# A change to a kernel

A Trainium2 kernel in raw Bass. Each change is traced through the code before it is run; then its result is given, and at the end why.

## The inputs

From the reference program:

~~~python
kernel_name = 'mk_decoder_preln_d1_seqx_r4_11f102'
~~~

The reference program's inputs, by name, type and shape:

~~~text
x: float32 [32, 256, 256]
ctx_1024: float32 [32, 256, 256]
L0_attn_ln1_w: float32 [256]
L0_attn_ln1_b: float32 [256]
L0_attn_ln2_w: float32 [256]
L0_attn_ln2_b: float32 [256]
L0_attn_att_tmk: float32 [1, 1, 256]
L0_attn_att_tmv: float32 [1, 1, 256]
L0_attn_att_tmr: float32 [1, 1, 256]
L0_attn_time_decay: float32 [256]
L0_attn_time_first: float32 [256]
L0_attn_Wk: float32 [256, 256]
L0_attn_Wv: float32 [256, 256]
L0_attn_Wr: float32 [256, 256]
L0_attn_Wo: float32 [256, 256]
L0_attn_ffn_tmk: float32 [1, 1, 256]
L0_attn_ffn_tmr: float32 [1, 1, 256]
L0_attn_Wkey: float32 [1024, 256]
L0_attn_Wrec: float32 [256, 256]
L0_attn_Wval: float32 [256, 1024]
L0_ffn_U1: float32 [256, 64]
L0_ffn_V1: float32 [64, 1024]
L0_ffn_b1: float32 [1024]
L0_ffn_U2: float32 [1024, 64]
L0_ffn_V2: float32 [64, 256]
L0_ffn_b2: float32 [256]
~~~

## The kernel

This version passes the check below. Parts that the changes do not touch are left out, as marked.

~~~python
from contextlib import ExitStack
import concourse.bass as bass
from concourse import mybir
ALU = mybir.AluOpType
ACT = mybir.ActivationFunctionType
AX = mybir.AxisListType
F32 = mybir.dt.float32
P = 128
C = 256
CH = C // P
T = 256
SEQ = 2
W = SEQ * T
TT = W // P
NH, HD = 16, 16
FF = 1024
FT = FF // P
# ... lines 18 to 24 left out
HB = 4
NB = NH // HB
# ... lines 27 to 32 stand in the diff
        parts.append(("rect", i, at))
        at += HB * (HB * i) * HD
    for r in range(HB):
        parts.append(("row", r, at))
        at += NB * (r + 1) * HD
    return parts, at
def value_parts():
    parts, at = [], 0
    for i in range(NB):
        keys = HB * (i + 1)
# ... lines 43 to 45 left out
def build(nc, x, ctx, vecs, b2, wk, wv, wr, wo, wkey, wrec, wval, u1, v1, u2, v2, out):
# ... lines 47 to 53 left out
    with ExitStack() as stack:
        def sb(name, shape):
            return stack.enter_context(nc.sbuf_tensor(name, shape, F32))
        def sem(name):
            return stack.enter_context(nc.semaphore(name))
        vec = sb("vec", [P, B1_AT + FT])
# ... lines 60 to 67 left out
        w_v2 = sb("w_v2", [P, C])
        ident = sb("ident", [P, P])
        decay = sb("decay", [P, CH])
        decay_row = sb("decay_row", [P, CH, T])
        ceil_col = sb("ceil_col", [P, CH])
# ... lines 73 to 75 left out
        def col(name, f):
            at = VECS.index(name) * CH + f
# ... lines 78 to 85 stand in the diff
        num = sb("num", [P, CH, W])
        x1 = [sb(f"x1_{p}", [P, TT, C]) for p in range(2)]
        n2 = sb("n2", [P, TT, C])
        n4 = n2
        gate_rec = sb("gate_rec", [P, TT, C])
        hidden = sb("hidden", [P, FT, W])
        x2 = [sb(f"x2_{p}", [P, TT, C]) for p in range(2)]
        q = sb("q", [P, TT, C])
        kv_ctx = [sb(f"kv_ctx{p}", [P, TT, C]) for p in range(2)]
        v_dh = sb("v_dh", [P, TT, HD, NH])
        prod = [sb(f"prod{s}", [P, max(S_SIZE, V_SIZE)]) for s in range(3)]
        score = sb("score", [P, TT * NH, NH])
# ... lines 98 to 113 stand in the diff
        bank = [psum[:, n, :] for n in range(8)]
        TR1_BANK = [2, 3]
        K_BANK = [0, 1]
# ... lines 117 to 119 left out
        TR2_BANK = [6, 7]
# ... lines 121 to 127 left out
        Y_BANK = [0, 1]
        x_added = sem("x_added")
# ... lines 130 to 145 stand in the diff
        xk2_done, xr2_done = sem("xk2_done"), sem("xr2_done")
        n4T_done = sem("n4T_done")
        k_mm, v_mm, r_mm = sem("k_mm"), sem("v_mm"), sem("r_mm")
        r_gate = sem("r_gate")
        pp_done, rise_done = sem("pp_done"), sem("rise_done")
        split_done, ceil_done = sem("split_done"), sem("ceil_done")
        e1_exp, e2_exp, rr_exp = sem("e1_exp"), sem("e2_exp"), sem("rr_exp")
        e2v_done, rv_done, num_done, den_done = sem("e2v_done"), sem("rv_done"), sem("num_done"), sem("den_done")
        aa_done, bb_done = sem("aa_done"), sem("bb_done")
        den_ln, den_inv = sem("den_ln"), sem("den_inv")
        gnum_done, rwkv_done = sem("gnum_done"), sem("rwkv_done")
        wo_mm, x1_done = sem("wo_mm"), sem("x1_done")
        rec_mm, key_mm, val_mm = sem("rec_mm"), sem("key_mm"), sem("val_mm")
        rec_gate, relu_done, square_done = sem("rec_gate"), sem("relu_done"), sem("square_done")
        gated_done, x2_done = sem("gated_done"), sem("x2_done")
        s_prod, v_prod, s_sum, v_sum = sem("s_prod"), sem("v_prod"), sem("s_sum"), sem("v_sum")
        top_done, shift_done, prob_done = sem("top_done"), sem("shift_done"), sem("prob_done")
        mass_done, inv_done, v_dh_done = sem("mass_done"), sem("inv_done"), sem("v_dh_done")
        o_norm, x3_done = sem("o_norm"), sem("x3_done")
        u1_mm, v1_mm, down_mm, v2_mm = sem("u1_mm"), sem("v1_mm"), sem("down_mm"), sem("v2_mm")
        pT_done, qT_done, gelu_done = sem("pT_done"), sem("qT_done"), sem("gelu_done")
        y_done = sem("y_done")
        block = stack.enter_context(nc.Block())
        def upto(g, per, k=None):
            return per * g + (per if k is None else k)
        def some(g):
            return not isinstance(g, int) or g > 0
        def drive(eng, fill, step, drain, enter=None):
# ... lines 174 to 179 left out
                step(i + 1, (LOOP[0] + 1) % 2, lambda lag: True)
            for i in range(LOOP[1], LAST):
# ... lines 182 to 189 stand in the diff
            return t[:, SEQ * f:SEQ * f + SEQ, 0:T]
        def pair(t, s):
            return t[:, 2 * s:2 * s + 2, :].rearrange("p t c -> p (t c)")
        x_g = x.rearrange("(g s) (h p) c -> g p (s h) c", s=SEQ, p=P)
        ctx_g = ctx.rearrange("(g s) (h p) c -> g p (s h) c", s=SEQ, p=P)
        out_g = out.rearrange("(g s) (h p) c -> g p (s h) c", s=SEQ, p=P)
        @block.sync
        def _(sp):
            sp.dma_start(vec[:, :], vecs).then_inc(vec_loaded, 16)
# ... lines 199 to 211 left out
            def load_x(g):
                if some(g):
                    sp.wait_ge(n1_done, upto(g - 1, 1))
                    sp.dma_start(x_in[:, :, :], x_g[g]).then_inc(x_loaded, 16)
            def load_ctx(g, par):
# ... lines 217 to 220 left out
                sp.dma_start(kv_ctx[par][:, :, :], ctx_g[g]).then_inc(ctx_loaded, 16)
            def store_out(g, par):
                sp.wait_ge(y_done, upto(g, 2))
                sp.dma_start(out_g[g], x3[par][:, :, :]).then_inc(out_stored, 16)
# ... lines 225 to 234 left out
        def _(pool):
# ... lines 236 to 239 left out
            pool.memset(score[:, :, :], MASKED * float(HD) ** 0.5)
# ... lines 241 to 248 stand in the diff
            pool.memset(eps_col[:, :], EPS).then_inc(const_done, 1)
            pool.wait_ge(const_done, 1)
            def score_products(g, par, t, slot):
                if t == 0:
                    pool.wait_ge(ctx_loaded, 16 * (g + 1))
                    pool.wait_ge(q_done, upto(g, 1))
                qh = q[:, t, :].rearrange("p (h d) -> p h d", h=NH)
                kh = kv_ctx[par][:, t, :].rearrange("p (h d) -> p h d", h=NH)
                qb = q[:, t, :].rearrange("p (b r d) -> p b r d", b=NB, r=HB)
                kb = kv_ctx[par][:, t, :].rearrange("p (b r d) -> p b r d", b=NB, r=HB)
                for kind, n, at in S_PARTS:
# ... lines 260 to 269 left out
                    ins = pool.tensor_tensor(o, a, b, ALU.mult)
                ins.then_inc(s_prod, 1)
# ... lines 272 to 280 left out
            def value_products(g, t, slot):
# ... lines 282 to 286 left out
                for n, keys, at in V_PARTS:
                    shape = [P, HB, HD, keys]
                    o = prod[slot][:, at:at + HB * HD * keys].rearrange("p (a d b) -> p a d b", a=HB, d=HD)
                    ins = pool.tensor_tensor(
                        o, ph[:, HB * n:HB * n + HB, 0:keys].unsqueeze(2).to_broadcast(shape),
                        vh[:, :, 0:keys].unsqueeze(1).to_broadcast(shape), ALU.mult)
                ins.then_inc(v_prod, 1)
            def add_x(g, par):
                pool.wait_ge(n2_done, upto(g, 1))
# ... lines 296 to 298 left out
                pool.dma_start(x1[par][:, :, :], x_g[g], accum_op=ALU.add).then_inc(x_added, 16)
# ... lines 300 to 367 left out
        def _(act):
# ... lines 369 to 374 left out
            act.wait_ge(vec_loaded, 16)
# ... lines 376 to 409 stand in the diff
                    act.wait_ge(x1_done, upto(g - 2, 2))
                normalise(1, g, n1[par], x_in, n1_done)
            def normalise_2(g, par):
                normalise(2, g, n2, x1[par], n2_done)
            def normalise_3(g, par):
                if some(g):
                    act.wait_ge(s_prod, upto(g - 1, 4))
# ... lines 417 to 454 stand in the diff
            def split_rise(g, f):
                act.wait_ge(rise_done, upto(g, 2, f + 1))
                if some(g):
                    act.wait_ge(bb_done, upto(g - 1, 2, f + 1))
                    act.wait_ge(e2v_done, upto(g - 1, 2, f + 1))
                act.activation(bank[K_BANK[f]], rr[:, f, :], ACT.Relu)
                act.activation(e2[:, f, :], rr[:, f, :], ACT.Relu, scale=-1.0).then_inc(split_done, 1)
            def below_ceiling(g, f):
                act.wait_ge(split_done, upto(g, 2, f + 1))
                act.activation(rr[:, f, :], rr[:, f, :], ACT.Relu, bias=ceil_col[:, f:f + 1], scale=-1.0)\
                    .then_inc(ceil_done, 1)
            def exp_e2(g, f):
                act.wait_ge(split_done, upto(g, 2, f + 1))
                act.activation(e2[:, f, :], e2[:, f, :], ACT.Exp, scale=-1.0).then_inc(e2_exp, 1)
            def exp_e1(g, f):
                act.wait_ge(split_done, upto(g, 2, f + 1))
                act.activation(bank[K_BANK[f]], bank[K_BANK[f]], ACT.Exp, scale=-1.0).then_inc(e1_exp, 1)
# ... lines 472 to 475 left out
            def ln_den(g, f):
                act.wait_ge(den_done, upto(g, 2, f + 1))
                act.activation(rr[:, f, :], rr[:, f, :], ACT.Ln, scale=2.0).then_inc(den_ln, 1)
            def inverse_den(g, f):
                act.wait_ge(den_ln, upto(g, 2, f + 1))
                act.activation(rr[:, f, :], rr[:, f, :], ACT.Exp, scale=-1.0).then_inc(den_inv, 1)
            def gate_of_rec(g, s):
# ... lines 483 to 485 left out
                act.activation(pair(gate_rec, s), bank[REC_BANK[s]], ACT.Tanh, scale=0.5).then_inc(rec_gate, 1)
            def relu(g, j):
                act.wait_ge(key_mm, upto(g, 8, j + 1))
                act.activation(hidden[:, j, :], bank[KEY_BANK[j]], ACT.Relu).then_inc(relu_done, 1)
# ... lines 490 to 492 left out
            def values_by_dim(g, par):
# ... lines 494 to 496 left out
                act.activation(v_dh[:, :, :, :], kv_ctx[par][:, :, :].rearrange("p t (h d) -> p t d h", h=NH),
                               ACT.Copy).then_inc(v_dh_done, 1)
# ... lines 499 to 503 left out
            def copy_n4T(g, f):
# ... lines 505 to 507 left out
                act.activation(n4T[:, f, :], bank[TR4_BANK[f]], ACT.Copy).then_inc(n4T_done, 1)
# ... lines 509 to 513 left out
            def both_halves(j):
                lo, hi = LOW_BANK[j // 2], HIGH_BANK[j // 2]
                at = (W // 2) * (j % 2)
# ... lines 517 to 520 left out
            def gelu(g, j):
                act.wait_ge(v1_mm, upto(g, 4, j // 2 + 1))
                act.activation(seqs(hidden, j), both_halves(j), ACT.Gelu_apprx_tanh,
                               bias=vec[:, B1_AT + j:B1_AT + j + 1]).then_inc(gelu_done, 1)
# ... lines 525 to 529 left out
            def step(i, p, on):
# ... lines 531 to 582 left out
                if on(3):
# ... lines 584 to 588 left out
                    square(i - 3, 5)
# ... lines 590 to 616 stand in the diff
                if on(2):
# ... lines 618 to 663 left out
                if on(4):
                    if on(3):
                        act.wait_ge(tr2_mm, upto(i - 3, 2))
# ... lines 667 to 689 left out
                if on(2):
                    if on(4):
                        act.wait_ge(tr4_mm, upto(i - 4, 2))
                    elif on(3):
                        act.wait_ge(tr2_mm, upto(i - 3, 2))
# ... lines 695 to 697 left out
                    gate_of_r(i - 1, 1)
# ... lines 699 to 717 stand in the diff
                        act.wait_ge(val_mm, upto(i - 3, 9, 2))
# ... lines 719 to 735 left out
                if on(4):
# ... lines 737 to 739 left out
                    elif on(5):
# ... lines 741 to 749 stand in the diff
                        act.wait_ge(val_mm, upto(i - 3, 9, 6))
# ... lines 751 to 783 left out
                if on(4):
# ... lines 785 to 791 stand in the diff
        def _(pe):
            pe.wait_ge(ident_done, 2)
            pe.wait_ge(const_done, 1)
            def feature_major(to, f, w, src, done):
                for fi in range(CH):
                    mm = pe.matmul(to[:, :], w[:, fi, P * f:P * f + P], src[:, fi, :],
                                   start=(fi == 0), stop=(fi == CH - 1))
                mm.then_inc(done, 1)
            def token_major(to, s, src, w, done):
# ... lines 801 to 805 left out
                mm.then_inc(done, 1)
            def transposes(to, f, src, done):
                for t in range(TT):
                    mm = pe.transpose(to[:, P * t:P * t + P], src[:, t, P * f:P * f + P], ident[:, :])
                mm.then_inc(done, 1)
            def transpose_1(g, par, f):
                pe.wait_ge(n1_done, upto(g, 1))
                transposes(bank[TR1_BANK[f]], f, n1[par], tr1_mm)
            def project_k(g, f):
                if not some(g):
                    pe.wait_ge(att_w_loaded, 16 * 3)
                pe.wait_ge(xk_done, upto(g, 2))
                feature_major(bank[K_BANK[f]], f, w_k, xk, k_mm)
            def project_v(g, f):
                pe.wait_ge(xv_done, upto(g, 2))
                feature_major(bank[V_BANK[f]], f, w_v, xv, v_mm)
            def project_r(g, f):
                pe.wait_ge(xr_done, upto(g, 2))
# ... lines 824 to 829 left out
            def transpose_2(g, f):
                pe.wait_ge(n2_done, upto(g, 1))
                transposes(bank[TR2_BANK[f]], f, n2, tr2_mm)
            def project_rec(g, s):
                pe.wait_ge(xr2_done, upto(g, 2))
                token_major(bank[REC_BANK[s]], s, xr, w_rec, rec_mm)
            def project_key(g, j):
                pe.wait_ge(xk2_done, upto(g, 2))
# ... lines 838 to 865 left out
            def project_v1(g, jj):
                pe.wait_ge(pT_done, upto(g, 1))
                for j in (2 * jj, 2 * jj + 1):
                    at = (W // 2) * (j % 2)
# ... lines 870 to 894 left out
            def step(i, p, on):
# ... lines 896 to 967 left out
                if on(1):
# ... lines 969 to 973 left out
                        pe.wait_ge(rv_done, upto(i - 2, 2))
# ... lines 975 to 981 stand in the diff
                    project_val_first(i - 3, 1)
# ... lines 983 to 989 left out
                if on(1):
# ... lines 991 to 995 left out
                        pe.wait_ge(gnum_done, upto(i - 2, 2, 1))
# ... lines 997 to 1003 stand in the diff
                    project_val_last(i - 3, 0)
# ... lines 1005 to 1019 left out
                if on(2):
                    if on(3):
                        pe.wait_ge(x2_done, upto(i - 3, 2, 1))
# ... lines 1023 to 1029 stand in the diff
                        pe.wait_ge(gelu_done, upto(i - 5, 8, 6))
                    elif on(2):
                        pe.wait_ge(rv_done, upto(i - 2, 2, 1))
                    project_v(i - 1, 0)
                if on(2):
                    if on(3):
                        pe.wait_ge(x2_done, upto(i - 3, 2))
# ... lines 1037 to 1043 stand in the diff
                        pe.wait_ge(gelu_done, upto(i - 5, 8, 6))
                    elif on(2):
# ... lines 1046 to 1091 left out
                if on(2):
                    if on(2):
                        pe.wait_ge(x1_done, upto(i - 2, 2, 1))
# ... lines 1095 to 1097 left out
                if on(4):
                    if on(1):
                        pe.wait_ge(rv_done, upto(i - 1, 2, 1))
                    elif on(3):
                        pe.wait_ge(relu_done, upto(i - 3, 8, 5))
                    elif on(5):
                        pe.wait_ge(gelu_done, upto(i - 5, 8, 6))
                    if on(4):
                        pe.wait_ge(pT_done, upto(i - 4, 1))
                    elif on(1):
                        pe.wait_ge(rv_done, upto(i - 1, 2))
                    elif on(3):
                        pe.wait_ge(relu_done, upto(i - 3, 8, 6))
                    elif on(5):
                        pe.wait_ge(gelu_done, upto(i - 5, 8, 6))
                    project_v1(i - 4, 0)
                if on(2):
                    if on(2):
                        pe.wait_ge(x1_done, upto(i - 2, 2))
# ... lines 1117 to 1223 left out
        def _(dve):
            dve.wait_ge(decay_exp, 1)
            dve.tensor_scalar(decay[:, :], decay[:, :], -1.0, None, ALU.mult).then_inc(decay_done, 1)
            dve.memset(decay_row[:, :, :], 1.0).then_inc(decay_done, 1)
            dve.wait_ge(decay_done, 2)
            for f in range(CH):
                dve.tensor_scalar(decay_row[:, f, :], decay_row[:, f, :], decay[:, f:f + 1], None, ALU.mult)\
                    .then_inc(decay_done, 1)
            dve.wait_ge(vec_loaded, 16)
            first = VECS.index("time_first") * CH
            dve.tensor_tensor(ceil_col[:, :], vec[:, first:first + CH], decay[:, :], ALU.add).then_inc(decay_done, 1)
            dve.wait_ge(decay_done, 5)
            dve.tensor_scalar(ceil_col[:, :], ceil_col[:, :], -1.0, GAP, ALU.mult, ALU.add).then_inc(decay_done, 1)
# ... lines 1237 to 1244 stand in the diff
                ins.then_inc(stats_read[n], 1)
# ... lines 1246 to 1278 stand in the diff
            def mean_2(g):
                mean_of(2, g, 2)
            def stats_3(g, par, s):
                dve.wait_ge(x2_done, upto(g, 2, s + 1))
                stats_of(3, x2[par], (2 * s, 2 * s + 1))
            def mean_3(g):
                mean_of(3, g, 2)
            def stats_4(g, par, s):
                dve.wait_ge(x3_done, upto(g, 2, s + 1))
# ... lines 1288 to 1313 stand in the diff
                    ins = dve.tensor_tensor_scan(pp[:, SEQ * f + s, 1:T + 1], decay_row[:, f, :],
                                                 bank[K_BANK[f]][:, T * s:T * s + T], START, ALU.add, ALU.max)
                ins.then_inc(pp_done, 1)
            def rise(g, f):
                dve.wait_ge(pp_done, upto(g, 2, f + 1))
                if some(g):
                    dve.wait_ge(rwkv_done, upto(g - 1, 2, f + 1))
                k = by_seq(K_BANK[f])
                dve.scalar_tensor_tensor(out=seqs(rr, f), in0=k, scalar=decay[:, f:f + 1],
                                         in1=before(pp, f), op0=ALU.subtract, op1=ALU.subtract)\
                    .then_inc(rise_done, 1)
            def weigh_token(g, f):
# ... lines 1326 to 1329 left out
                dve.tensor_tensor(num[:, f, :], e2[:, f, :], bank[V_BANK[f]], ALU.mult).then_inc(e2v_done, 1)
            def weigh_bonus(g, f):
# ... lines 1332 to 1334 left out
                dve.tensor_tensor(num[:, f, :], rr[:, f, :], bank[V_BANK[f]], ALU.mult).then_inc(rv_done, 1)
            def scan_bb(g, f):
# ... lines 1337 to 1340 left out
                for s in range(SEQ):
                    cols = slice(T * s, T * s + T)
                    ins = dve.tensor_tensor_scan(bb[:, SEQ * f + s, 1:T + 1], bank[K_BANK[f]][:, cols],
                                                 e2[:, f, cols], 0.0, ALU.mult, ALU.add)
                ins.then_inc(bb_done, 1)
            def scan_aa(g, f):
# ... lines 1347 to 1350 left out
                for s in range(SEQ):
                    cols = slice(T * s, T * s + T)
                    ins = dve.tensor_tensor_scan(aa[:, SEQ * f + s, 1:T + 1], bank[K_BANK[f]][:, cols],
                                                 num[:, f, cols], 0.0, ALU.mult, ALU.add)
                ins.then_inc(aa_done, 1)
            def gate_num(g, f):
                dve.wait_ge(r_gate, upto(g, 2, f + 1))
                dve.wait_ge(num_done, upto(g, 2, f + 1))
                dve.scalar_tensor_tensor(out=num[:, f, :], in0=bank[R_BANK[f]], scalar=1.0,
                                         in1=num[:, f, :], op0=ALU.add, op1=ALU.mult).then_inc(gnum_done, 1)
            def first_residual(g, par, s):
                dve.wait_ge(wo_mm, upto(g, 2, s + 1))
                dve.wait_ge(back_done, upto(g, 1))
                if some(g - 1):
                    dve.wait_ge(x2_done, upto(g - 2, 2, s + 1))
                for t in (2 * s, 2 * s + 1):
                    ins = dve.scalar_tensor_tensor(
# ... lines 1368 to 1370 left out
            def gate_values(g, s):
# ... lines 1372 to 1374 left out
                dve.scalar_tensor_tensor(out=b, in0=pair(gate_rec, s), scalar=1.0, in1=b,
                                         op0=ALU.add, op1=ALU.mult).then_inc(gated_done, 1)
            def second_residual(g, par, s):
                dve.wait_ge(gated_done, upto(g, 2, s + 1))
                dve.wait_ge(x_added, 16 * (g + 1))
                if some(g - 1):
                    dve.wait_ge(x3_done, upto(g - 2, 2, s + 1))
                dve.scalar_tensor_tensor(out=pair(x2[par], s), in0=bank[VAL_BANK[s]], scalar=0.5,
                                         in1=pair(x1[par], s), op0=ALU.mult, op1=ALU.add).then_inc(x2_done, 1)
# ... lines 1384 to 1388 left out
            def sum_scores(g, t, slot):
# ... lines 1390 to 1393 left out
                for kind, n, at in S_PARTS:
# ... lines 1395 to 1400 left out
                    src = prod[slot][:, at:at + m * k * HD].rearrange("p (a b d) -> p a b d", a=m, b=k)
                    ins = dve.tensor_reduce(o, src, AX.X, ALU.add)
                ins.then_inc(s_sum, 1)
            def top_scores(g, s):
# ... lines 1405 to 1408 left out
                dve.tensor_reduce(top[:, rows], score[:, rows, :], AX.X, ALU.max).then_inc(top_done, 1)
            def sum_mass(g, s):
                rows = slice(2 * NH * s, 2 * NH * s + 2 * NH)
                dve.wait_ge(prob_done, upto(g, 2, s + 1))
                dve.tensor_reduce(mass[:, rows], prob[:, rows, :], AX.X, ALU.add).then_inc(mass_done, 1)
            def inverse_mass(g, s):
                rows = slice(2 * NH * s, 2 * NH * s + 2 * NH)
                dve.wait_ge(mass_done, upto(g, 2, s + 1))
                dve.reciprocal(mass[:, rows], mass[:, rows]).then_inc(inv_done, 1)
            def sum_values(g, t, slot):
                dve.wait_ge(v_prod, upto(g, 4, t + 1))
                if t == 0 and some(g):
                    dve.wait_ge(x3_done, upto(g - 1, 2))
                if t == 2:
                    dve.wait_ge(x3_done, upto(g, 2, 1))
# ... lines 1424 to 1434 stand in the diff
                    .then_inc(o_norm, 1)
            def third_residual(g, par, s):
# ... lines 1437 to 1443 stand in the diff
                if s == 0 and some(g):
                    dve.wait_ge(out_stored, 16 * g)
                dve.tensor_tensor(pair(x3[par], s), bank[Y_BANK[s]], pair(x3[par], s), ALU.add).then_inc(y_done, 1)
            def step(i, p, on):
# ... lines 1448 to 1454 left out
                if on(4):
                    third_residual(i - 4, p, 0)
# ... lines 1457 to 1470 stand in the diff
                    scan_pp(i - 1, 0)
# ... lines 1472 to 1483 left out
                    mean_3(i - 3)
                if on(1):
                    scan_pp(i - 1, 1)
                if on(2):
                    first_residual(i - 2, p, 0)
                if on(1):
# ... lines 1490 to 1502 stand in the diff
                    stats_2(i - 2, p, 0)
# ... lines 1504 to 1526 left out
                if on(1):
# ... lines 1528 to 1547 stand in the diff
                    last_residual(i - 4, p, 1)
# ... lines 1549 to 1583 left out
~~~

## The check

Each version is built for the chip and then run in the instruction-level simulator with its race detector on. The run must end, and the outputs must be finite and agree with the reference within bounds. A version can fail by a data race, a semaphore race, a deadlock, NaN or inf, wrong values, a read of memory that it has not written, or a refusal by the build. The simulator fills memory that was never written with NaN and refuses most reads of bytes that still belong to an earlier tile.

## Change 1, to the kernel above

~~~diff
--- before.py
+++ after.py
@@ -27,6 +27,8 @@
 VECS = ["ln1_w", "ln1_b", "ln2_w", "ln2_b", "att_tmk", "att_tmv", "att_tmr", "time_decay",
         "time_first", "ffn_tmk", "ffn_tmr"]
 B1_AT = len(VECS) * CH
+MIXES = [("att_tmk", "ln1"), ("att_tmv", "ln1"), ("att_tmr", "ln1"), ("ffn_tmk", "ln2"), ("ffn_tmr", "ln2")]
+SUM_BANK = 5
 def score_parts():
     parts, at = [], 0
     for i in range(1, NB):
@@ -78,8 +80,8 @@
             return vec[:, at:at + 1]
         x_in = sb("x_in", [P, TT, C])
         n1 = [sb(f"n1_{p}", [P, TT, C]) for p in range(2)]
-        other = sb("other", [P, B1_AT])
-        h1, h2 = (sb(n, [P, CH * SEQ, T + 1]) for n in ("h1", "h2"))
+        now_w, before_w = (sb(n, [P, len(MIXES) * CH]) for n in ("now_w", "before_w"))
+        lone = sb("lone", [P, len(MIXES) * CH, SEQ])
         xk, xv, xr = (sb(n, [P, CH, W]) for n in ("xk", "xv", "xr"))
         pp, aa, bb = (sb(n, [P, CH * SEQ, T + 1]) for n in ("pp", "aa", "bb"))
         e2, rr = (sb(n, [P, CH, W]) for n in ("e2", "rr"))
@@ -98,16 +100,14 @@
         prob = sb("prob", [P, TT * NH, NH])
         top = sb("top", [P, TT * NH])
         mass = sb("mass", [P, TT * NH])
-        o_sum = sb("o_sum", [P, 2 * C])
         x3 = [sb(f"x3_{p}", [P, TT, C]) for p in range(2)]
         n4T = sb("n4T", [P, CH, W])
         pT, qT = (sb(n, [P, W // 2]) for n in ("pT", "qT"))
         stat = {n: sb(f"stat{n}", [P, TT, 6]) for n in (1, 2, 3, 4)}
-        mv = {n: sb(f"mv{n}", [P, TT, 2]) for n in (1, 2, 3, 4)}
+        mv = {n: sb(f"mv{n}", [P, TT, 3]) for n in (1, 2, 3, 4)}
         lnv = {n: sb(f"lnv{n}", [P, TT]) for n in (1, 2, 3, 4)}
-        rstd = {n: sb(f"rstd{n}", [P, TT]) for n in (1, 2, 3, 4)}
         shift = {n: sb(f"shift{n}", [P, TT]) for n in (1, 2, 3, 4)}
-        lnc, ln_ratio = sb("lnc", [P, TT]), sb("ln_ratio", [P, TT])
+        lnc, ratio = sb("lnc", [P, TT]), sb("ratio", [P, TT, 2])
         waited = sb("waited", [P, 4])
         back = [sb(f"back{p}", [P, TT]) for p in range(2)]
         psum = stack.enter_context(nc.psum_tensor("psum", [P, 8, 512], F32))
@@ -130,16 +130,16 @@
         x_loaded, ctx_loaded, out_stored = sem("x_loaded"), sem("ctx_loaded"), sem("out_stored")
         vec_loaded, att_w_loaded, rest_w_loaded = sem("vec_loaded"), sem("att_w_loaded"), sem("rest_w_loaded")
         ident_done, const_done, decay_exp, decay_done = sem("ident_done"), sem("const_done"), sem("decay_exp"), sem("decay_done")
-        other_done, pad_done = sem("other_done"), sem("pad_done")
+        coef_done, minus_done = sem("coef_done"), sem("minus_done")
         stats_read = {n: sem(f"stats_read{n}") for n in (1, 2, 3, 4)}
         mean_var = {n: sem(f"mean_var{n}") for n in (1, 2, 3, 4)}
         ln_done = {n: sem(f"ln_done{n}") for n in (1, 2, 3, 4)}
         rstd_done = {n: sem(f"rstd_done{n}") for n in (1, 2, 3, 4)}
         shift_ready = {n: sem(f"shift_ready{n}") for n in (1, 2, 3, 4)}
-        back_done = sem("back_done")
+        ratio_done, back_done = sem("ratio_done"), sem("back_done")
         n1_done, n2_done, q_done, n4_done = sem("n1_done"), sem("n2_done"), sem("q_done"), sem("n4_done")
+        normalised = {1: n1_done, 2: n2_done, 3: q_done, 4: n4_done}
         tr1_mm, tr2_mm, tr4_mm = sem("tr1_mm"), sem("tr2_mm"), sem("tr4_mm")
-        h1_done, h2_done = sem("h1_done"), sem("h2_done")
         ak_done, av_done, ar_done = sem("ak_done"), sem("av_done"), sem("ar_done")
         gk_done, gr_done = sem("gk_done"), sem("gr_done")
         xk_done, xv_done, xr_done = sem("xk_done"), sem("xv_done"), sem("xr_done")
@@ -182,8 +182,6 @@
                 drain(i, i % 2, lambda lag, i=i: 0 <= i - lag < NG)
         def seqs(t, f):
             return t[:, f, :].rearrange("p (s t) -> p s t", s=SEQ)
-        def now(t, f):
-            return t[:, SEQ * f:SEQ * f + SEQ, 1:T + 1]
         def by_seq(b):
             return psum[:, b, :].rearrange("p (s t) -> p s t", s=SEQ)
         def before(t, f):
@@ -241,8 +239,6 @@
             pool.memset(pp[:, :, 0:1], START)
             pool.memset(aa[:, :, 0:1], 0.0)
             pool.memset(bb[:, :, 0:1], 0.0)
-            pool.memset(h1[:, :, 0:1], 0.0)
-            pool.memset(h2[:, :, 0:1], 0.0)
             pool.memset(ones[:, :], 1.0)
             pool.memset(eps2_col[:, :], EPS * EPS)
             pool.memset(gap_col[:, :], GAP)
@@ -376,34 +372,32 @@
             at = VECS.index("time_decay") * CH
             act.activation(decay[:, :], vec[:, at:at + CH], ACT.Exp).then_inc(decay_exp, 1)
             act.wait_ge(const_done, 1)
+            act.wait_ge(coef_done, 2 * len(MIXES) + 1)
             def variance_ln(n, g):
                 act.wait_ge(mean_var[n], upto(g, 1))
                 act.activation(lnv[n][:, :], mv[n][:, :, 1], ACT.Ln, bias=eps_col[:, :]).then_inc(ln_done[n], 1)
             def rstd_of(n, g):
                 act.wait_ge(ln_done[n], upto(g, 1))
-                if some(g):
-                    act.wait_ge(shift_ready[n], upto(g - 1, 1))
-                act.activation(rstd[n][:, :], lnv[n][:, :], ACT.Exp, scale=-0.5).then_inc(rstd_done[n], 1)
+                act.activation(mv[n][:, :, 1], lnv[n][:, :], ACT.Exp, scale=-0.5).then_inc(rstd_done[n], 1)
             def both_ln(g):
                 act.wait_ge(mean_var[1], upto(g, 1))
-                if some(g):
-                    act.wait_ge(shift_ready[1], upto(g - 1, 1))
                 act.activation(lnv[1][:, :], mv[1][:, :, 1], ACT.Ln, bias=eps_col[:, :])
                 act.activation(lnc[:, :], mv[1][:, :, 1], ACT.Ln, bias=eps2_col[:, :], scale=1.0 + EPS)\
                     .then_inc(ln_done[1], 1)
             def both_rstd(g):
                 act.wait_ge(ln_done[1], upto(g, 1))
-                act.activation(rstd[1][:, :], lnc[:, :], ACT.Exp, scale=-0.5).then_inc(rstd_done[1], 1)
-            def scale_back(g, par):
-                act.wait_ge(shift_ready[1], upto(g, 1))
-                if some(g - 1):
-                    act.wait_ge(x1_done, upto(g - 2, 2))
-                act.activation(back[par][:, :], ln_ratio[:, :], ACT.Exp, scale=0.5).then_inc(back_done, 1)
+                act.activation(mv[1][:, :, 1], lnc[:, :], ACT.Exp, scale=-0.5).then_inc(rstd_done[1], 1)
+            def back_ratio(g):
+                act.wait_ge(ln_done[1], upto(g, 1))
+                if some(g):
+                    act.wait_ge(back_done, upto(g - 1, 1))
+                act.activation(ratio[:, :, 0], lnc[:, :], ACT.Exp, scale=0.5)
+                act.activation(ratio[:, :, 1], lnv[1][:, :], ACT.Exp, scale=-0.5).then_inc(ratio_done, 1)
             def normalise(n, g, dst, src, done):
                 act.wait_ge(shift_ready[n], upto(g, 1))
                 for t in range(TT):
                     ins = act.activation(dst[:, t, :], src[:, t, :], ACT.Identity,
-                                         bias=shift[n][:, t:t + 1], scale=rstd[n][:, t:t + 1])
+                                         bias=shift[n][:, t:t + 1], scale=mv[n][:, t, 1:2])
                 ins.then_inc(done, 1)
             def normalise_1(g, par):
                 if some(g - 1):
@@ -417,38 +411,28 @@
                 normalise(3, g, q, x2[par], q_done)
             def normalise_4(g, par):
                 normalise(4, g, n4, x3[par], n4_done)
-            def affine_1(g, f):
+            def share_before(dst, f, src, m):
+                if f == 0:
+                    act.activation(dst[:, :, :].rearrange("p c (s t) -> p c s t", s=SEQ)[:, :, :, 0],
+                                   lone[:, CH * m:CH * m + CH, :], ACT.Copy)
+                norm = MIXES[m][1]
+                return act.activation(seqs(dst, f)[:, :, 1:T], by_seq(src)[:, :, 0:T - 1], ACT.Identity,
+                                      bias=col(norm + "_b", f), scale=before_w[:, CH * m + f:CH * m + f + 1])
+            def att_before_k(g, f):
                 act.wait_ge(tr1_mm, upto(g, 2, f + 1))
-                if some(g):
-                    act.wait_ge(xk_done, upto(g - 1, 2, f + 1))
-                    act.wait_ge(xv_done, upto(g - 1, 2, f + 1))
-                    act.wait_ge(xr_done, upto(g - 1, 2, f + 1))
-                act.activation(now(h1, f), by_seq(TR1_BANK[f]), ACT.Identity,
-                               bias=col("ln1_b", f), scale=col("ln1_w", f)).then_inc(h1_done, 1)
-            def own_share(dst, f, src, name):
-                return act.activation(seqs(dst, f), now(src, f), ACT.Identity, scale=col(name, f))
-            def att_own_k(g, f):
-                act.wait_ge(h1_done, upto(g, 2, f + 1))
-                own_share(xk, f, h1, "att_tmk").then_inc(ak_done, 1)
-            def att_own_v(g, f):
-                act.wait_ge(h1_done, upto(g, 2, f + 1))
-                own_share(xv, f, h1, "att_tmv").then_inc(av_done, 1)
-            def att_own_r(g, f):
-                act.wait_ge(h1_done, upto(g, 2, f + 1))
-                own_share(xr, f, h1, "att_tmr").then_inc(ar_done, 1)
-            def affine_2(g, f):
+                share_before(xk, f, TR1_BANK[f], 0).then_inc(ak_done, 1)
+            def att_before_v(g, f):
+                act.wait_ge(tr1_mm, upto(g, 2, f + 1))
+                share_before(xv, f, TR1_BANK[f], 1).then_inc(av_done, 1)
+            def att_before_r(g, f):
+                act.wait_ge(tr1_mm, upto(g, 2, f + 1))
+                share_before(xr, f, TR1_BANK[f], 2).then_inc(ar_done, 1)
+            def ffn_before_k(g, f):
                 act.wait_ge(tr2_mm, upto(g, 2, f + 1))
-                if some(g):
-                    act.wait_ge(xk2_done, upto(g - 1, 2, f + 1))
-                    act.wait_ge(xr2_done, upto(g - 1, 2, f + 1))
-                act.activation(now(h2, f), by_seq(TR2_BANK[f]), ACT.Identity,
-                               bias=col("ln2_b", f), scale=col("ln2_w", f)).then_inc(h2_done, 1)
-            def ffn_own_k(g, f):
-                act.wait_ge(h2_done, upto(g, 2, f + 1))
-                own_share(xk, f, h2, "ffn_tmk").then_inc(gk_done, 1)
-            def ffn_own_r(g, f):
-                act.wait_ge(h2_done, upto(g, 2, f + 1))
-                own_share(xr, f, h2, "ffn_tmr").then_inc(gr_done, 1)
+                share_before(xk, f, TR2_BANK[f], 3).then_inc(gk_done, 1)
+            def ffn_before_r(g, f):
+                act.wait_ge(tr2_mm, upto(g, 2, f + 1))
+                share_before(xr, f, TR2_BANK[f], 4).then_inc(gr_done, 1)
             def gate_of_r(g, f):
                 act.wait_ge(r_mm, upto(g, 2, f + 1))
                 act.activation(bank[R_BANK[f]], bank[R_BANK[f]], ACT.Tanh, scale=0.5).then_inc(r_gate, 1)
@@ -590,27 +574,24 @@
                     square(i - 3, 6)
                     square(i - 3, 7)
                 if on(1):
-                    affine_1(i - 1, 0)
-                    affine_1(i - 1, 1)
-                if on(1):
                     if on(3):
                         act.wait_ge(key_mm, upto(i - 3, 8))
                     elif on(2):
                         act.wait_ge(k_mm, upto(i - 2, 2))
-                    att_own_k(i - 1, 0)
+                    att_before_k(i - 1, 0)
                 if on(1):
                     if on(2):
                         act.wait_ge(v_mm, upto(i - 2, 2))
-                    att_own_v(i - 1, 0)
+                    att_before_v(i - 1, 0)
                 if on(1):
                     if on(3):
                         act.wait_ge(rec_mm, upto(i - 3, 2))
                     elif on(2):
                         act.wait_ge(r_mm, upto(i - 2, 2))
-                    att_own_r(i - 1, 0)
-                    att_own_k(i - 1, 1)
-                    att_own_v(i - 1, 1)
-                    att_own_r(i - 1, 1)
+                    att_before_r(i - 1, 0)
+                    att_before_k(i - 1, 1)
+                    att_before_v(i - 1, 1)
+                    att_before_r(i - 1, 1)
                 if on(3):
                     use_table(GELU_SET)
                     gate_of_rec(i - 3, 1)
@@ -699,19 +680,17 @@
                 if on(4):
                     copy_pT(i - 4)
                 if on(2):
-                    affine_2(i - 2, 0)
-                if on(2):
                     if on(1):
                         act.wait_ge(k_mm, upto(i - 1, 2))
                     elif on(3):
                         act.wait_ge(key_mm, upto(i - 3, 8))
-                    ffn_own_k(i - 2, 0)
+                    ffn_before_k(i - 2, 0)
                 if on(2):
                     if on(1):
                         act.wait_ge(r_mm, upto(i - 1, 2))
                     elif on(3):
                         act.wait_ge(rec_mm, upto(i - 3, 2))
-                    ffn_own_r(i - 2, 0)
+                    ffn_before_r(i - 2, 0)
                 if on(4):
                     use_table(GELU_SET)
                     if on(3):
@@ -741,9 +720,8 @@
                         act.wait_ge(down_mm, upto(i - 5, 4, 2))
                     gelu(i - 4, 3)
                 if on(2):
-                    affine_2(i - 2, 1)
-                    ffn_own_k(i - 2, 1)
-                    ffn_own_r(i - 2, 1)
+                    ffn_before_k(i - 2, 1)
+                    ffn_before_r(i - 2, 1)
                 if on(4):
                     use_table(GELU_SET)
                     if on(3):
@@ -785,7 +763,7 @@
                     copy_qT(i - 4)
                 if on(0):
                     use_table(EXP_SET)
-                    scale_back(i, p)
+                    back_ratio(i)
                     normalise_1(i, p)
             drive(act, step, step, step, lambda: use_table(EXP_SET))
         @block.tensor
@@ -975,7 +953,8 @@
                     transpose_1(i - 1, 1 - p, 1)
                 if on(3):
                     if on(3):
-                        pe.wait_ge(h2_done, upto(i - 3, 2, 1))
+                        pe.wait_ge(xk2_done, upto(i - 3, 2, 1))
+                        pe.wait_ge(xr2_done, upto(i - 3, 2, 1))
                     elif on(4):
                         pe.wait_ge(x2_done, upto(i - 4, 2, 1))
                     project_val_first(i - 3, 0)
@@ -997,7 +976,8 @@
                     project_k(i - 1, 0)
                 if on(3):
                     if on(3):
-                        pe.wait_ge(h2_done, upto(i - 3, 2))
+                        pe.wait_ge(xk2_done, upto(i - 3, 2))
+                        pe.wait_ge(xr2_done, upto(i - 3, 2))
                     elif on(4):
                         pe.wait_ge(x2_done, upto(i - 4, 2))
                     project_val(i - 3, 2)
@@ -1023,7 +1003,9 @@
                     project_o(i - 2, 0)
                 if on(1):
                     if on(1):
-                        pe.wait_ge(h1_done, upto(i - 1, 2, 1))
+                        pe.wait_ge(xk_done, upto(i - 1, 2, 1))
+                        pe.wait_ge(xv_done, upto(i - 1, 2, 1))
+                        pe.wait_ge(xr_done, upto(i - 1, 2, 1))
                     elif on(3):
                         pe.wait_ge(relu_done, upto(i - 3, 8, 5))
                     elif on(5):
@@ -1037,7 +1019,9 @@
                     project_o(i - 2, 1)
                 if on(1):
                     if on(1):
-                        pe.wait_ge(h1_done, upto(i - 1, 2))
+                        pe.wait_ge(xk_done, upto(i - 1, 2))
+                        pe.wait_ge(xv_done, upto(i - 1, 2))
+                        pe.wait_ge(xr_done, upto(i - 1, 2))
                     elif on(3):
                         pe.wait_ge(relu_done, upto(i - 3, 8, 6))
                     elif on(5):
@@ -1237,8 +1221,23 @@
             dve.wait_ge(decay_done, 6)
             dve.wait_ge(const_done, 1)
             dve.wait_ge(vec_loaded, 16)
-            dve.tensor_scalar(other[:, :], vec[:, 0:B1_AT], -1.0, 1.0, ALU.mult, ALU.add).then_inc(other_done, 1)
-            dve.wait_ge(other_done, 1)
+            for n in (1, 2, 3, 4):
+                dve.memset(mv[n][:, :, 2:3], -1.0).then_inc(minus_done, 1)
+            def both_cols(name):
+                at = VECS.index(name) * CH
+                return vec[:, at:at + CH]
+            for m, (mix, norm) in enumerate(MIXES):
+                cols = slice(CH * m, CH * m + CH)
+                dve.tensor_tensor(now_w[:, cols], both_cols(mix), both_cols(norm + "_w"), ALU.mult).then_inc(coef_done, 1)
+                dve.tensor_tensor(lone[:, cols, :], both_cols(mix).unsqueeze(2).to_broadcast([P, CH, SEQ]),
+                                  both_cols(norm + "_b").unsqueeze(2).to_broadcast([P, CH, SEQ]), ALU.mult)\
+                    .then_inc(coef_done, 1)
+            dve.wait_ge(coef_done, 2 * len(MIXES))
+            for m, (mix, norm) in enumerate(MIXES):
+                cols = slice(CH * m, CH * m + CH)
+                ins = dve.tensor_tensor(before_w[:, cols], both_cols(norm + "_w"), now_w[:, cols], ALU.subtract)
+            ins.then_inc(coef_done, 1)
+            dve.wait_ge(minus_done, 4)
             def stats_of(n, src, tiles):
                 for t in tiles:
                     ins = dve.bn_stats(stat[n][:, t, :], src[:, t, :])
@@ -1246,33 +1245,32 @@
             def mean_of(n, g, parts=1):
                 dve.wait_ge(stats_read[n], upto(g, parts))
                 if some(g):
-                    dve.wait_ge(ln_done[n], upto(g - 1, 1))
+                    dve.wait_ge(normalised[n], upto(g - 1, 1))
                 dve.memset(waited[:, n - 1:n], 0.0)
                 for t in range(TT):
-                    ins = dve.bn_aggr(mv[n][:, t, :], stat[n][:, t, :])
+                    ins = dve.bn_aggr(mv[n][:, t, 0:2], stat[n][:, t, :])
                 ins.then_inc(mean_var[n], 1)
             def stats_1(g):
                 dve.wait_ge(x_loaded, 16 * (g + 1))
                 stats_of(1, x_in, range(TT))
             def mean_1(g):
                 mean_of(1, g)
-            def shift_of(n, g, done):
+            def shift_of(n, g):
                 dve.wait_ge(rstd_done[n], upto(g, 1))
-                if some(g):
-                    dve.wait_ge(done, upto(g - 1, 1))
-                return dve.scalar_tensor_tensor(out=shift[n][:, :], in0=mv[n][:, :, 0], scalar=-1.0,
-                                                in1=rstd[n][:, :], op0=ALU.mult, op1=ALU.mult)
+                dve.tensor_reduce(shift[n][:, :], mv[n][:, :, :], AX.X, ALU.mult).then_inc(shift_ready[n], 1)
             def shift_1(g):
-                if some(g):
-                    dve.wait_ge(back_done, upto(g - 1, 1))
-                shift_of(1, g, n1_done)
-                dve.tensor_tensor(ln_ratio[:, :], lnc[:, :], lnv[1][:, :], ALU.subtract).then_inc(shift_ready[1], 1)
+                shift_of(1, g)
             def shift_2(g):
-                shift_of(2, g, n2_done).then_inc(shift_ready[2], 1)
+                shift_of(2, g)
             def shift_3(g):
-                shift_of(3, g, q_done).then_inc(shift_ready[3], 1)
+                shift_of(3, g)
             def shift_4(g):
-                shift_of(4, g, n4_done).then_inc(shift_ready[4], 1)
+                shift_of(4, g)
+            def scale_back(g, par):
+                dve.wait_ge(ratio_done, upto(g, 1))
+                if some(g - 1):
+                    dve.wait_ge(x1_done, upto(g - 2, 2))
+                dve.tensor_reduce(back[par][:, :], ratio[:, :, :], AX.X, ALU.mult).then_inc(back_done, 1)
             def stats_2(g, par, s):
                 dve.wait_ge(x1_done, upto(g, 2, s + 1))
                 stats_of(2, x1[par], (2 * s, 2 * s + 1))
@@ -1288,26 +1286,24 @@
                 stats_of(4, x3[par], (2 * s, 2 * s + 1))
             def mean_4(g):
                 mean_of(4, g, 2)
-            def add_before(dst, f, src, name):
-                at = VECS.index(name) * CH + f
-                out = seqs(dst, f)
-                return dve.scalar_tensor_tensor(out=out, in0=before(src, f), scalar=other[:, at:at + 1],
-                                                in1=out, op0=ALU.mult, op1=ALU.add)
-            def att_before_k(g, f):
+            def add_now(dst, f, src, m):
+                return dve.scalar_tensor_tensor(out=dst[:, f, :], in0=bank[src], scalar=now_w[:, CH * m + f:CH * m + f + 1],
+                                                in1=dst[:, f, :], op0=ALU.mult, op1=ALU.add)
+            def att_now_k(g, f):
                 dve.wait_ge(ak_done, upto(g, 2, f + 1))
-                add_before(xk, f, h1, "att_tmk").then_inc(xk_done, 1)
-            def att_before_v(g, f):
+                add_now(xk, f, TR1_BANK[f], 0).then_inc(xk_done, 1)
+            def att_now_v(g, f):
                 dve.wait_ge(av_done, upto(g, 2, f + 1))
-                add_before(xv, f, h1, "att_tmv").then_inc(xv_done, 1)
-            def att_before_r(g, f):
+                add_now(xv, f, TR1_BANK[f], 1).then_inc(xv_done, 1)
+            def att_now_r(g, f):
                 dve.wait_ge(ar_done, upto(g, 2, f + 1))
-                add_before(xr, f, h1, "att_tmr").then_inc(xr_done, 1)
-            def ffn_before_k(g, f):
+                add_now(xr, f, TR1_BANK[f], 2).then_inc(xr_done, 1)
+            def ffn_now_k(g, f):
                 dve.wait_ge(gk_done, upto(g, 2, f + 1))
-                add_before(xk, f, h2, "ffn_tmk").then_inc(xk2_done, 1)
-            def ffn_before_r(g, f):
+                add_now(xk, f, TR2_BANK[f], 3).then_inc(xk2_done, 1)
+            def ffn_now_r(g, f):
                 dve.wait_ge(gr_done, upto(g, 2, f + 1))
-                add_before(xr, f, h2, "ffn_tmr").then_inc(xr2_done, 1)
+                add_now(xr, f, TR2_BANK[f], 4).then_inc(xr2_done, 1)
             def scan_pp(g, f):
                 dve.wait_ge(k_mm, upto(g, 2, f + 1))
                 for s in range(SEQ):
@@ -1424,11 +1420,11 @@
                 for n, keys, at in V_PARTS:
                     src = prod[slot][:, at:at + HB * HD * keys].rearrange("p (a b) -> p a b", b=keys)
                     row = C * (t % 2) + HB * HD * n
-                    ins = dve.tensor_reduce(o_sum[:, row:row + HB * HD], src, AX.X, ALU.add)
+                    ins = dve.tensor_reduce(bank[SUM_BANK][:, row:row + HB * HD], src, AX.X, ALU.add)
                 ins.then_inc(v_sum, 1)
             def over_mass(g, s):
                 rows = slice(2 * NH * s, 2 * NH * s + 2 * NH)
-                o = o_sum[:, :].rearrange("p (h d) -> p h d", d=HD)
+                o = bank[SUM_BANK].rearrange("p (h d) -> p h d", d=HD)
                 dve.wait_ge(v_sum, upto(g, 4, 2 * s + 2))
                 dve.wait_ge(inv_done, upto(g, 2, s + 1))
                 dve.tensor_tensor(o, o, mass[:, rows].unsqueeze(2).to_broadcast([P, 2 * NH, HD]), ALU.mult)\
@@ -1437,7 +1433,7 @@
                 dve.wait_ge(o_norm, upto(g, 2, s + 1))
                 if some(g - 1):
                     dve.wait_ge(out_stored, 16 * (g - 1))
-                dve.tensor_tensor(pair(x3[par], s), o_sum[:, :], pair(x2[par], s), ALU.add).then_inc(x3_done, 1)
+                dve.tensor_tensor(pair(x3[par], s), bank[SUM_BANK], pair(x2[par], s), ALU.add).then_inc(x3_done, 1)
             def last_residual(g, par, s):
                 dve.wait_ge(v2_mm, upto(g, 1))
                 dve.wait_ge(n4_done, upto(g, 1))
@@ -1457,14 +1453,14 @@
                     stats_4(i - 4, p, 0)
                     sum_values(i - 4, 2, 0)
                 if on(1):
-                    att_before_k(i - 1, 0)
-                    att_before_k(i - 1, 1)
-                    att_before_v(i - 1, 0)
+                    att_now_k(i - 1, 0)
+                    att_now_k(i - 1, 1)
+                    att_now_v(i - 1, 0)
                 if on(3):
                     gate_values(i - 3, 0)
                 if on(1):
-                    att_before_v(i - 1, 1)
-                    att_before_r(i - 1, 0)
+                    att_now_v(i - 1, 1)
+                    att_now_r(i - 1, 0)
                 if on(3):
                     second_residual(i - 3, 1 - p, 0)
                 if on(1):
@@ -1490,13 +1486,14 @@
                     rise(i - 1, 1)
                 if on(0):
                     shift_1(i)
+                    scale_back(i, p)
                 if on(3):
                     shift_3(i - 3)
                 if on(4):
                     third_residual(i - 4, p, 1)
                     stats_4(i - 4, p, 1)
                 if on(1):
-                    att_before_r(i - 1, 1)
+                    att_now_r(i - 1, 1)
                 if on(4):
                     mean_4(i - 4)
                 if on(2):
@@ -1528,20 +1525,20 @@
                     gate_num(i - 1, 0)
                     gate_num(i - 1, 1)
                 if on(2):
-                    ffn_before_k(i - 2, 0)
+                    ffn_now_k(i - 2, 0)
                 if on(3):
                     sum_scores(i - 3, 1, 1)
                     top_scores(i - 3, 0)
                 if on(2):
-                    ffn_before_k(i - 2, 1)
+                    ffn_now_k(i - 2, 1)
                 if on(3):
                     sum_scores(i - 3, 2, 2)
                 if on(2):
-                    ffn_before_r(i - 2, 0)
+                    ffn_now_r(i - 2, 0)
                 if on(4):
                     last_residual(i - 4, p, 0)
                 if on(2):
-                    ffn_before_r(i - 2, 1)
+                    ffn_now_r(i - 2, 1)
                 if on(3):
                     sum_scores(i - 3, 3, 0)
                 if on(4):
~~~

### Trace

1. The diff, hunk by hunk.
 - `MIXES` (five pairs) and `SUM_BANK = 5` are added.
 - `other`, `h1`, `h2`, `o_sum`, `rstd`, `ln_ratio` go. `now_w`, `before_w` [P,10], `lone` [P,10,2] and `ratio` [P,TT,2] come; `mv` grows from 2 to 3 columns.
 - Semaphores `other_done`, `pad_done`, `h1_done`, `h2_done` go; `coef_done`, `minus_done`, `ratio_done` and the dict `normalised` come.
 - Helper `now` and the h1/h2 memsets go.
 - ACT: rstd is written into `mv[n][:, :, 1]`. `scale_back` becomes `back_ratio`. The affine and own-share steps become `share_before`, which reads TR1/TR2 banks into xk/xv/xr. The step order is edited.
 - PE: waits on `h1_done`/`h2_done` become waits on xk/xv/xr or xk2/xr2.
 - DVE: a coefficient prologue; shift by `tensor_reduce` with mult; `scale_back` moves here; `add_now` reads the TR banks; value sums go to bank 5; the step is renamed, with `scale_back(i, p)` after `shift_1(i)`.

2. Coefficients. Old: mix·(w·n_t + b) + (1−mix)·(w·n_{t−1} + b), with zero before the first token. New: `now_w` = mix·w, `before_w` = w − mix·w, bias b, so for t ≥ 1 the sum is now_w·n_t + before_w·n_{t−1} + b. At t = 0, `lone` = mix·b gives mix·(w·n_0 + b). The algebra agrees. `coef_done`: 5 × 2 = 10, then one on the last subtraction, total 11 = `2 * len(MIXES) + 1`. All increments come from DVE in sequence; DVE waits for 10, ACT for 11. Consistent.

3. `share_before` writes the t = 0 column of both f when f == 0. Can it overwrite a half that PE still reads? The waits before the f = 0 calls include `key_mm(i-3, 8)`, `k_mm(i-2, 2)`, `v_mm(i-2, 2)`, `rec_mm(i-3, 2)`: full counts covering both halves. The copy precedes the activation that increments `ak_done`, on ACT, which the Trainium skill's TensorE page calls strict FIFO. Closed.

4. `mv` reuse. For group g+1, `bn_aggr` rewrites columns 0:2 while `normalise` of g may read column 1 as scale. `dve.wait_ge(normalised[n], upto(g - 1, 1))` orders that. Shift for g+1 waits on rstd of g+1, which follows `mean_var` of g+1, which follows normalise of g, so the removed wait is carried transitively. Column 2 comes from the memset; `dve.wait_ge(minus_done, 4)` precedes use. `both_ln` lost its `shift_ready` wait, but `mean_var[1]` of g+1 follows `n1_done` of g, issued on ACT after `back_ratio(g)`. Closed.

5. Values. Shift = mean·rstd·(−1). `back` = exp(0.5·lnc)·exp(−0.5·lnv) = exp(0.5·(lnc − lnv)), as before. Whether the builder takes `tensor_reduce` with mult is not shown; nothing printed forbids it.

6. Bank 5. The tables for V, R, KEY, REC and others are left out, so a clash cannot be traced. Operands are legal: `over_mass` and `third_residual` each take one PSUM input and one SBUF input on VectorE, fp32.

7. Do ACT and DVE read one TR bank at once? After `att_before_k(0,0)` raises `ak_done`, DVE's `att_now_k(0,0)` reads bank 2 while ACT goes on to `att_before_v(0,0)`, also on bank 2. No wait orders these. The skill's PSUM page counts two reads by different engines on one bank and quadrant as a collision. Both are reads, so no data depends on the order; whether the check's detector reports read against read is not known. It stays a possible fault.

8. The moved `scale_back`. On DVE:
`shift_1(i)` / `scale_back(i, p)` and inside, `dve.wait_ge(ratio_done, upto(g, 1))`.
The only increment is in `back_ratio`, called in the ACT step at
`use_table(EXP_SET)` / `back_ratio(i)` / `normalise_1(i, p)`,
the very end of ACT's step i. What does ACT need from DVE before reaching its end?

9. Step 0. With no lag above 0 on, ACT's `ln_done[1]` can be met from `mean_1(0)`, which `shift_1(0)` already needs. `back_ratio(0)` runs, `ratio_done` = 1, `scale_back(0)` waits for 1 and passes.

10. Step 1, lags 0 and 1 on. DVE runs `att_now_k`, `att_now_v`, `att_now_r(0, 0)`, the scans and rises, `shift_1(1)`, then `scale_back(1)`, which waits `ratio_done >= 2`. Only after that, in the printed order, comes `att_now_r(0, 1)`, the second `xr_done` increment for group 0.
 ACT in the same step has `gate_of_r(i - 1, 1)` well before `back_ratio(i)`. It waits `r_mm >= upto(0, 2, 2)` = 2.
 PE's `project_r(0, f)` begins with `pe.wait_ge(xr_done, upto(g, 2))`, that is `xr_done >= 2` for either f.
 `xr_done` is 1, since `att_now_r(0, 1)` sits behind `scale_back(1)`.
 The ring: DVE waits for ACT's `back_ratio(1)`; ACT cannot get past `gate_of_r(0, 1)` without PE; PE waits for DVE's `att_now_r(0, 1)`.

11. Could another line break the ring? `xr_done` is raised only by `att_now_r`, once per f. `ratio_done` has one increment. Both ACT calls stand in one step function, gate before ratio, and a wait blocks that engine's stream. The old code held: `scale_back` was on ACT, and `shift_1(i)` on DVE waited only for rstd and the previous group's results, so at that point DVE did not need the end of ACT's current step.

12. A second ring in step 2 confirms it: ACT's `ffn_before_k(0, 0)` needs `tr2_mm`, hence `n2_done`, hence `shift_2(0)`, hence `stats_2(0, p, 0)`, which DVE issues after `scale_back(2)`. ACT's `back_ratio(2)` lies after `ffn_before_k(0, 0)`. Same stall, through other lines.

13. Weighing. The wait ring at step 1 is met on every schedule and rests on printed lines. The unordered reads of banks 2 and 3 come earlier in time, but count only if the detector treats read against read on one bank as a conflict. Bank 5 cannot be decided. The forecast is that the run stops in step 1 with DVE, ACT and PE waiting on each other.

Verdict before the run: it deadlocks (chance of passing: 4 in 100).

### Result

The version failed with a data race.

~~~text
PsumBankConflict: PSUM bank conflict (core 0): DVE READ(psum) and the earlier Activation READ(psum) both use PSUM bank 2, partitions 0-31, and nothing orders them: the earlier instruction is Activation instruction #16 and engine DVE is only synchronized with Activation instructions through #12.
Prior Instruction I-1193 : ACT Activation out=[dt.float32@xr_set+1:[[1024, 128], [256, 2], [1, 255]]] in=[dt.float32@psum_set+1024:[[4096, 128], [256, 2], [1, 255]], dt.float32@vec_set+2:[[30, 128], [1, 1]], dt.float32@before_w_set+4:[[10, 128], [1, 1]], 0] func=ActivationFunctionType.Identity  update:S[ar_done]++1
Current Instruction I-5937 : DVE TensorScalarPtr wait:S[ak_done]>=1 out=[dt.float32@xk_set:[[1024, 128], [1, 512]]] in=[dt.float32@psum_set+1024:[[4096, 128], [1, 512]], dt.float32@now_w_set:[[10, 128], [1, 1]], dt.float32@xk_set:[[1024, 128], [1, 512]]] op0=AluOpType.mult reverse0=False op1=AluOpType.add reverse1=False apply_transpose=False is_tensor_scalar_addr=False is_scalar_tensor_tensor=True is_tensor_tensor_scan=False negate_second_output=False  update:S[xk_done]++1
~~~

## Trying a fix

Step 7 found this fault: I-1193 is `att_before_r(0, 0)`, I-5937 `att_now_k(0, 0)`, whose `ak_done` wait covers only the first ACT reader. `ffn_now_k` repeats the slip on banks 6 and 7. Step 10's ring lies behind it; `scale_back` belongs one step later.

~~~diff
--- before.py
+++ after.py
@@ -1292,4 +1292,5 @@
             def att_now_k(g, f):
                 dve.wait_ge(ak_done, upto(g, 2, f + 1))
+                dve.wait_ge(ar_done, upto(g, 2, f + 1))
                 add_now(xk, f, TR1_BANK[f], 0).then_inc(xk_done, 1)
             def att_now_v(g, f):
@@ -1301,4 +1302,5 @@
             def ffn_now_k(g, f):
                 dve.wait_ge(gk_done, upto(g, 2, f + 1))
+                dve.wait_ge(gr_done, upto(g, 2, f + 1))
                 add_now(xk, f, TR2_BANK[f], 3).then_inc(xk2_done, 1)
             def ffn_now_r(g, f):
@@ -1457,4 +1459,5 @@
                     att_now_k(i - 1, 1)
                     att_now_v(i - 1, 0)
+                    scale_back(i - 1, 1 - p)
                 if on(3):
                     gate_values(i - 3, 0)
@@ -1487,5 +1490,4 @@
                 if on(0):
                     shift_1(i)
-                    scale_back(i, p)
                 if on(3):
                     shift_3(i - 3)
~~~

`ar_done` and `gr_done` mark ACT's last read of each transposed bank, so DVE starts its reads afterwards. ACT reaches them without DVE's later work. In the next step `scale_back(i - 1, 1 - p)` follows ACT work issued after `back_ratio(i - 1)`, and still precedes the `first_residual` that needs it. The remaining risk is bank 5, whose other users, if any, are left out, and the new PE waits on `xr_done`. A pass is more likely than not. Chance of passing: 72 in 100.

The patched version passed the check.

The run confirms that the patched version builds, ends and agrees within bounds; it was not run on a chip. The patch cures the fault, giving up the overlap of ACT's later reads of a transposed bank with DVE's first. `scale_back` now runs a step later, still before `first_residual`. The `gr_done` wait and that move were not run alone, so neither the second conflict nor the ring is proven by a run. That ACT reaches `ar_done` and `gr_done` without DVE's later work rested in part on left-out lines; the run, which ended, agrees with it.

## Why change 1 failed

The rule is the message's and that of the Trainium skill's PSUM page: two engines on one bank × quadrant at once collide, ScalarE read against VectorE read included, and colliding reads mostly return wrong data. On a chip the results can be harmed whenever the reads overlap. Before the change, in this path, `affine_1` and `affine_2` on ACT read the banks, and DVE read `h1` and `h2` in SBUF.

The trace in hindsight. Step 7 found the place and then left it open: "Both are reads, so no data depends on the order; whether the check's detector reports read against read is not known." As colliding reads mostly return wrong data, the results do depend on keeping the reads apart. It also named only `att_before_v`; `att_before_r` reads bank 2 unordered too, and the message names that one. It passed over banks 6 and 7, where `ffn_now_k` waits only on `gk_done`.

Step 13 then ranked the ring first, although it saw that the reads come earlier. `att_now_k(i - 1, 0)` stands before `shift_1(i)` and `scale_back(i, p)` in the DVE step, and no wait orders its read against ACT's later reads of the bank. Step 13's forecast and the verdict of a deadlock were therefore wrong. So was its clause that the reads count only if the detector treats them as a conflict: on a chip they collide whatever a check reports.

The ring of steps 8 to 12 follows from the printed waits, provided that `r_mm` is raised only by `project_r`, whose end is left out, but the conflict stopped the run before it.

To carry over. When a change lets a second engine read a PSUM bank that another engine reads several times, check that every read of the one engine is ordered, before or after, against every read of the other on the same bank and quadrant, not just against the one producing its operand. Waiting for the other engine's last read is one way to do it. Read against read counts as a conflict, just as an access that writes does.
